# A change to a kernel

A Trainium2 kernel in raw Bass. Each change is traced through the code before it is run; then its result is given, and at the end why.

## The inputs

From the reference program:

~~~python
kernel_name = 'mk_flamingo_gated_d4_seqx_r8_2bd6b6'
~~~

The reference program's inputs, by name, type and shape:

~~~text
x: float32 [4, 512, 128]
ctx_1024: float32 [4, 77, 128]
mask_1x1xSxS2_ik0: int32 [1, 1, 512, 77]
g_xattn: float32 [4]
g_ffn: float32 [4]
L0_xattn_Wq: float32 [1024, 128]
L0_xattn_Wk: float32 [1024, 128]
L0_xattn_Wv: float32 [1024, 128]
L0_xattn_Wu: float32 [128, 1024]
L0_xattn_bu: float32 [128]
L0_xattn_qn_w: float32 [64]
L0_xattn_qn_b: float32 [64]
L0_xattn_kn_w: float32 [64]
L0_xattn_kn_b: float32 [64]
L0_ffn_W1: float32 [128, 512]
L0_ffn_b1: float32 [512]
L0_ffn_W2: float32 [512, 128]
L0_ffn_b2: float32 [128]
L1_xattn_gamma_media: float32 [128]
L1_xattn_beta_media: float32 [128]
L1_xattn_gamma_lat: float32 [128]
L1_xattn_beta_lat: float32 [128]
L1_xattn_Wq: float32 [128, 1024]
L1_xattn_bq: float32 [1024]
L1_xattn_Wkv: float32 [128, 2048]
L1_xattn_bkv: float32 [2048]
L1_xattn_Wo: float32 [1024, 128]
L1_xattn_bo: float32 [128]
L1_ffn_gate_w: float32 [128, 8]
L1_ffn_fc_w: float32 [8, 128, 512]
L1_ffn_proj_w: float32 [8, 512, 128]
L2_xattn_Wq: float32 [128, 128]
L2_xattn_Wkv: float32 [256, 128]
L2_xattn_Wo: float32 [128, 128]
L2_ffn_cn_w1: float32 [128, 128]
L2_ffn_cn_b1: float32 [128]
L2_ffn_cn_w2: float32 [128, 64]
L2_ffn_cn_b2: float32 [64]
L2_ffn_cn_w3: float32 [64, 32]
L2_ffn_cn_b3: float32 [32]
L2_ffn_cn_w4: float32 [32, 1]
L2_ffn_cn_b4: float32 [1]
L2_ffn_gc_w1: float32 [128, 64]
L2_ffn_gc_b1: float32 [64]
L2_ffn_gc_w2: float32 [64, 32]
L2_ffn_gc_b2: float32 [32]
L2_ffn_gc_w3: float32 [32, 1]
L2_ffn_gc_b3: float32 [1]
L2_ffn_adaptive_range: float32 [1]
L3_xattn_wq_w: float32 [128, 128]
L3_xattn_wq_b: float32 [128]
L3_xattn_wk_w: float32 [128, 128]
L3_xattn_wk_b: float32 [128]
L3_xattn_wv_w: float32 [128, 128]
L3_xattn_wv_b: float32 [128]
L3_xattn_wo_w: float32 [128, 128]
L3_xattn_wo_b: float32 [128]
L3_ffn_Wr: float32 [128, 8]
L3_ffn_br: float32 [8]
L3_ffn_W1: float32 [8, 128, 512]
L3_ffn_b1: float32 [8, 512]
L3_ffn_W2: float32 [8, 512, 128]
L3_ffn_b2: float32 [8, 128]
~~~

## The kernel

This version passes the check below. Parts that the changes do not touch are left out, as marked.

~~~python
from contextlib import ExitStack
import numpy as np
import concourse.bass as bass
from concourse import mybir
B, L, D = 4, 512, 128
PAIRS, NS = 2, 2
NT = L // 128
KEYS = 77
CHUNKS = 5
ROWS8 = 8 * KEYS
H0, DH0 = 16, 64
H1 = 8
# ... lines 13 to 19 left out
I32 = mybir.dt.int32
AX = mybir.AxisListType.X
# ... lines 22 to 34 stand in the diff
ROWS = [("b2_3", 128)]
BIASED = (0, 1, 2, 6)
PAD = 128
def columns(parts):
    at, out = 0, {}
# ... lines 40 to 44 left out
    def __init__(self, sem, known, it, name, order=None, credit=0):
        self.sem, self.known, self.it, self.credit = sem, known.setdefault(name, {}), it, credit
# ... lines 47 to 49 left out
    def mark(self, *event):
        self.n += 1
        assert event not in self.seen
        self.seen[event] = self.n
        return self.sem, 1
    def at(self, *event):
        return self.value(self.order.get(event, 1) + self.credit)
# ... lines 57 to 59 left out
S0, S1, T0, T1, G0, G1 = range(6)
# ... lines 61 to 70 left out
def schedule():
    big, turn, gen = Rotor(S0, S1), Rotor(T0, T1), Rotor(G0, G1)
    wide = Rotor(S0, S1, T0, T1)
    st = []
    def do(kind, *args):
        st.append((kind, args))
# ... lines 77 to 84 left out
    def norm(l, s):
# ... lines 86 to 98 left out
    def small_attention(l, between={}):
        units = [(s, hf, t) for s in range(NS) for t in range(NT) for hf in range(2)]
# ... lines 101 to 140 left out
    for n in range(len(tiles) + 2):
# ... lines 142 to 161 left out
        if 6 <= n < 10:
            do("values0", (n - 6) // 2, n % 2, gen(), gen())
        before = slot
# ... lines 165 to 172 stand in the diff
    do("ffn_out", 0, gen())
    norm(2, 0)
    norm_turn(1, 1)
    hidden(1, 1, 0)
    do("ffn_out", 1, gen())
    def values1(s):
        return [("values1", s, c, h) for c in (4, 0, 1, 2, 3) for h in range(2)]
    def spare(k):
        return G0 if k < half + 2 else G1
    units = [(s, h, t) for s in range(NS) for h in range(H1) for t in range(NT)]
    n, half = len(units), H1 * NT
# ... lines 184 to 191 stand in the diff
            do("softmax1", *units[k], k, st[-1][1][-1])
        if k == 3:
            norm_stats(2, 1)
        if k == 4:
            norm_apply(2, 1)
        if k == half // 4:
# ... lines 198 to 203 stand in the diff
            norm_stats(3, 0)
        if k == half + 10:
            norm_apply(3, 0)
        if 3 <= k < n + 3:
# ... lines 208 to 215 stand in the diff
        if k == half + 12:
            do("norm_turn", 3, 0, spare(k))
        if k == half + 13:
            do("logits", 3, 0, spare(k))
        if 0 <= k - half - 14 < 3:
# ... lines 221 to 225 left out
    def moe(l, s, between={}):
# ... lines 227 to 251 left out
        for half in range(2):
# ... lines 253 to 297 left out
def program(nc, dram, known):
# ... lines 299 to 301 left out
    with ExitStack() as ctx:
        def sb(name, shape, dt=F32):
            return ctx.enter_context(nc.sbuf_tensor(name, shape, dt))
        def signal(name, order=None, credit=0):
            signals[name] = Signal(ctx.enter_context(nc.semaphore(name)), known, it, name, order, credit)
            return signals[name]
        W = {}
# ... lines 309 to 316 left out
        vcols, nv = columns(VECS)
        vec = sb("vec", [128, nv])
        rcols, nr = columns(ROWS)
        rows = sb("rows", [E, nr])
        def V(name, i=0, p=128):
            a = vcols[name][0] + i
            return vec[0:p, a:a + 1]
# ... lines 324 to 331 left out
        moe = sb("moe", [128, 8192])
        centre = sb("centre", [128, 16])
        scaled = sb("scaled", [128, 16])
        gates_t = sb("gates_t", [128, 8])
        x = sb("x", [128, NS, NT, 128])
        ctx_pad = sb("ctx_pad", [128, NS, 2 * PAD + KEYS])
        mix0 = sb("mix0", [128, H0, 128])
        mix1 = sb("mix1", [128, H1, 128])
        gbias = sb("gbias", [128, len(BIASED), 128])
# ... lines 341 to 347 stand in the diff
        rs = sb("rs", [128, NS, 3, NT])
# ... lines 349 to 355 stand in the diff
        arenaD = sb("arenaD", [128, 5120])
        probs = sb("probs", [128, 4464])
        nmax = sb("nmax", [128, 4, 8])
# ... lines 359 to 365 stand in the diff
            pass
        parts_all = sb("parts", [128, 8 * L], mybir.dt.float32r)
        psum = ctx.enter_context(nc.psum_tensor("psum", [128, 8 * 512], F32))
        qT0 = [a[:, 0:4096].rearrange("p (m q) -> p m q", m=8) for a in (arenaA, moe)]
        sq = arenaC[:, 0:1024]
        qn = arenaC[:, 1024:3072].rearrange("p (i n) -> p i n", i=2)
        rot, cur = [qh, kh], kh
# ... lines 373 to 379 stand in the diff
        kbd = [arenaD[:, 1280 * s:1280 * s + 16 * KEYS].rearrange("p (h k) -> p h k", h=16) for s in range(NS)]
        vsum = [arenaD[:, 2560 + 720 * s:3280 + 720 * s].rearrange("p (c g n) -> p c g n", c=CHUNKS, g=2)
                for s in range(NS)]
        cmp = probs[:, 3696:3696 + 3 * NT * E * E].rearrange("p (n c) -> p n c", n=3)
        gT = arenaD[0:E, 4096:4096 + L]
# ... lines 385 to 396 left out
        row_probs = [probs[:, i * 589:(i + 1) * 589] for i in range(4)]
        def slot(i, cols=None, p=128, at=0, p0=0):
            base = 1024 * i if i < 2 else 2048 + 512 * (i - 2)
            cols = cols if cols is not None else (1024 if i < 2 else 512)
            return psum[p0:p0 + p, base + at:base + at + cols]
        def scores_of(i):
            return slot(i).rearrange("p (r c) -> p r c", r=2)[:, :, 0:4 * KEYS]
        loaded = {g: signal("loaded_" + g) for g, _ in W_GROUPS}
        held_dve = signal("held_dve")
# ... lines 406 to 412 stand in the diff
        bias_added = signal("bias_added")
        loaded_x = [signal(f"loaded_x{s}") for s in range(NS)]
        loaded_ctx = signal("loaded_ctx")
        stored = [signal(f"stored_{s}") for s in range(NS)]
# ... lines 417 to 420 left out
        centred_small = signal("centred_small")
        filled = [signal(f"filled_{i}") for i in range(6)]
        free = [signal(f"free_{i}", order=f"filled_{i}", credit=1) for i in range(6)]
# ... lines 424 to 433 left out
        hroot_ready = signal("hroot_ready")
        exp_ready = signal("exp_ready")
# ... lines 436 to 442 stand in the diff
        unit_max = signal("unit_max")
# ... lines 444 to 459 left out
        def reader_did(*event):
            for i in range(6):
                if event in known[f"filled_{i}"]:
                    return free[i].at(*event)
            return unknown(free[0], event)
        def need(eng, *names):
            for g in sorted({group_of[n] for n in names}):
                eng.wait_ge(loaded[g].sem, 16)
# ... lines 468 to 475 left out
        NSMALL = 3
        block = ctx.enter_context(nc.Block())
        @block.sync
        def _(sp):
# ... lines 480 to 482 left out
            def load_context(at):
# ... lines 484 to 486 left out
                sp.dma_start(ctx_rows[:].rearrange("p s d -> p (s d)"),
                             dram["ctx"][:, bass.ds(at * (NS * 128), NS * 128)]).then_inc(loaded_ctx.sem, 16)
            def pair_moves(pair, last):
                it[0] = pair
                sp.wait_ge(*tensor_did("proj", 0, 1, NT - 1))
                sp.dma_start(moe[:], dram["w_moe1"]).then_inc(loaded_moe.sem, 16)
                sp.wait_ge(*reader_did("out", 3, 1, E - 1))
                sp.dma_start(moe[:], dram["w_moe3"]).then_inc(loaded_moe.sem, 16)
# ... lines 495 to 497 left out
                for s in range(NS):
                    sp.wait_ge(*reader_did("out", 7, s, E - 1))
# ... lines 500 to 505 left out
            load_context(0)
# ... lines 507 to 513 stand in the diff
                pair_moves(pair, False)
            pair_moves(PAIRS - 1, True)
            it[0] = 0
            for s in range(NS):
                sp.wait_ge(stored[s].sem, 16 * PAIRS)
        @block.tensor
        def _(pe):
            used = [0] * 6
            def take(i):
                used[i] += 1
                pe.wait_ge(*free[i].value(used[i]))
            def read(i, *event):
                if event not in known[f"filled_{i}"]:
                    pe.wait_ge(*reader_did(*event))
            def mm(out, lhsT, rhs, start=True, stop=True, shared=False):
                return nc.tensor.matmul(out, lhsT, rhs, start=start, stop=stop, skip_group_check=shared)
            def fold():
                pe.wait_ge(loaded_folds[0].sem, 16)
                for g in range(2):
                    for m in range(4):
                        for r in range(2):
                            half = slice(64 * r, 64 * r + 64)
                            last = mm(psum[:, 512 * (2 * g + r) + 128 * m:512 * (2 * g + r) + 128 * m + 128],
                                      wv0[half, 4 * g + m, :], wu0[half, 4 * g + m, :])
                    last.then_inc(folded.sem, 1)
                pe.wait_ge(loaded_folds[1].sem, 16)
                for h in range(H1):
                    last = mm(psum[:, 2048 + 128 * h:2176 + 128 * h], wv1[:, h, :], wo1[:, h, :])
# ... lines 542 to 548 stand in the diff
            def norm_turn(l, s, i):
                pe.wait_ge(*xn_ready.at(l, s))
                take(i)
                for t in range(NT):
# ... lines 553 to 559 stand in the diff
                    heads = [n for n in range(8) if 128 * c - KEYS < KEYS * n < 128 * c + 128]
                    for n in heads:
                        a = PAD + 128 * c - KEYS * n
                        last = mm(slot(j, 128) if c == 4 else slot(i, 128, at=128 * c), ctx_pad[:, s, a:a + 128],
# ... lines 564 to 587 left out
            def scores(l, s, hf, t, i):
                if l == 0:
                    read(i, "tq", s, 3, 1)
                else:
                    pe.wait_ge(*(rotated.at(l, s) if l == 4 else reader_did("q", l, s)))
# ... lines 593 to 637 left out
            def project_tile(l, s, t, i):
# ... lines 639 to 642 left out
                mm(slot(i, 128), oT[:, s, t * 128:(t + 1) * 128], W[w]).then_inc(*filled[i].mark("proj", l, s, t))
            def hidden(l, s, e, f, i):
# ... lines 645 to 649 left out
                if in_parts(l, s, e):
# ... lines 651 to 657 left out
                    mm(slot(i, L), wl, xh, start=False).then_inc(*filled[i].mark("hid", l, s, e, f))
# ... lines 659 to 662 left out
                mm(slot(i, L), W[w][:, c:c + 128], xnT[:, s, :]).then_inc(*filled[i].mark("hid", l, s, e, f))
# ... lines 664 to 678 left out
            def media_turn(s, i):
                pe.wait_ge(*mn_ready.at(s))
                take(i)
                tr(slot(i, KEYS), mn[:, s, :], KEYS).then_inc(*filled[i].mark("media", s))
            def values1(s, c, h, i):
                read(i, "norm", 2, s)
# ... lines 685 to 711 stand in the diff
                for c in (range(4), (4,))[r]:
                    p = KEYS if c == 4 else 128
                    last = tr(slot(i, 128, p, 128 * (c % 4)), row_probs[k % 4][:, 128 * c:128 * c + p], 128)
# ... lines 715 to 747 left out
            def project_heads(l, s, i, j, k, n):
# ... lines 749 to 758 left out
                mm(slot(j, L), W[wq], xnT[:, s, :]).then_inc(*filled[j].mark("q", l, s))
                if l == 4:
                    take(k)
                    mm(slot(k, L), W[wqr], xnT[:, s, :]).then_inc(*filled[k].mark("qr", l, s))
# ... lines 763 to 766 left out
            def global_net(s, part, i):
# ... lines 768 to 774 left out
                pe.sem_inc(held_pe.sem, 1)
                lhs, p, q = ((W["gw1"], 128, 64), (W["gw2"], 64, 32), (W["gw3"], 32, 128))[part]
                mm(slot(i, 1, q), lhs[0:p, :], gl[0:p, s, part:part + 1]).then_inc(*filled[i].mark("g", s, part))
            def cycle(s, c, stage, half, i):
                src, q = (xnT if c == 0 else cur)[:, s, :], slice(256 * half, 256 * half + 256)
                if stage == 0 and c:
                    pe.wait_ge(*coup_ready.at(s, c - 1, half))
# ... lines 782 to 792 left out
                last.then_inc(*filled[i].mark("cy", s, c, stage, half))
            def cycle_out(s, i):
                pe.wait_ge(*coup_ready.at(s, 2, 1))
                take(i)
                for t in range(NT):
                    last = tr(slot(i, 128, at=128 * t), cur[:, s, t * 128:(t + 1) * 128], 128)
                last.then_inc(*filled[i].mark("cyo", s))
# ... lines 800 to 806 stand in the diff
            need(pe, "ident")
            pe.wait_ge(consts_ready.sem, 6)
            pe.wait_ge(loaded_small.sem, 16 * NSMALL)
# ... lines 810 to 817 left out
        def _(act):
            def f(out, in_, func, **kw):
                return nc.scalar.activation(out, in_, func, **kw)
            def norm_turn(l, s, i):
                act.wait_ge(*filled[i].at("norm", l, s))
# ... lines 823 to 826 left out
                last.then_inc(*free[i].mark("norm", l, s))
            def repeat_context(s):
# ... lines 829 to 833 left out
                f(ctx_again[:, s, ROWS8:], c[:, 0:128 * CHUNKS - ROWS8], ACT.Copy).then_inc(*context_set.mark(s))
            def values0(s, h, i, j):
                act.wait_ge(*filled[i].at("v0", s, h, 0))
                f(v0[s][:, h, 0:4, :].rearrange("p c e -> p (c e)"), slot(i), ACT.Copy).then_inc(*free[i].mark("v0", s, h, 0))
                act.wait_ge(*filled[j].at("v0", s, h, 1))
                f(v0[s][:, h, 4, :], slot(j, 128), ACT.Copy).then_inc(*free[j].mark("v0", s, h, 1))
# ... lines 840 to 846 left out
            def head_root(s, k):
# ... lines 848 to 850 left out
                f(hn[0:p, 2 + 2 * n, :], hn[0:p, 1 + 2 * n, :], ACT.Sqrt, scale=1.0 / DH0, bias=eps[0:p, :]).then_inc(*hroot_ready.mark(s, k))
            prev_sq = [None]
            def turn_queries(s, k, n, h, i):
# ... lines 854 to 857 left out
                if k == 4:
                    act.wait_ge(*kbd0_clear.at(s))
                    for r in range(2):
                        half, a, b = slice(64 * r, 64 * r + 64), vcols["kw"][0], vcols["kb"][0]
                        last = f(kbd0[s][half, 4 * h:4 * h + 4, r, :], src[half, :, :], ACT.Identity,
                                 scale=vec[half, a:a + 1], bias=vec[half, b:b + 1])
                else:
                    last = f(qT0[s][:, 4 * h:4 * h + 4, k * 128:(k + 1) * 128], src, ACT.Identity,
                             scale=scaled[:, 0:1], bias=scaled[:, 1:2])
                last.then_inc(*free[i].mark("tq", s, k, h))
            def exp(l, s, hf, t, i, k):
# ... lines 869 to 875 left out
                act.wait_ge(*reader_did("sc", l, s, hf, t))
                f(unit_probs[k % 4], unit_probs[k % 4], ACT.Exp).then_inc(*exp_ready.mark(l, s, hf, t))
            def turn_probs(l, s, hf, t, k, r, i):
# ... lines 879 to 881 left out
                f(out, src, ACT.Copy).then_inc(*free[i].mark("tp", l, s, hf, t, r))
# ... lines 883 to 890 left out
            def hidden(l, s, e, fi, i):
# ... lines 892 to 895 left out
                f((hid_after if (l, s) == (1, 1) else hid[:, (e + s) % 2])[:, fi, :], slot(i, L), func, **kw).then_inc(*free[i].mark("hid", l, s, e, fi))
            def split_tokens(l, s):
                if l == 7:
                    act.wait_ge(*tensor_did("proj", 6, 1, NT - 1))
                act.wait_ge(*reader_did("norm", l, s))
                f(token_parts[s][0], xnT[:, s, :], ACT.Copy).then_inc(*high_part.mark("tokens", l, s))
# ... lines 902 to 906 left out
            def media_turn(s, i):
                act.wait_ge(*filled[i].at("media", s))
                f(mnT[:, s, :], slot(i, KEYS), ACT.Identity, scale=V("gm"), bias=V("bm"))\
                    .then_inc(*free[i].mark("media", s))
            def values1(s, c, h, i):
                if h == 1:
                    return
# ... lines 914 to 933 stand in the diff
                    (pT[k % 4][0:KEYS, 4, :], slot(i, 128, KEYS))
                f(out, src, ACT.Copy).then_inc(*free[i].mark("tp1", s, h, t, r))
            def gates(l, s, part):
                if part:
                    return
                act.wait_ge(*reader_did("logits", l, s))
                f(gt[:, s, 1, :], gt[:, s, 0, :], ACT.Exp).then_inc(*gate_exp.mark(l, s))
# ... lines 941 to 950 left out
            def cycle(s, c, stage, half, i):
# ... lines 952 to 954 left out
                act.wait_ge(*filled[i].at("cy", s, c, stage, half))
                if stage == 3 and c:
                    act.wait_ge(*coup_ready.at(s, c - 1, half))
                if stage < 3:
                    last = f(net[:, 4 * s + stage, q], slot(i, 256), ACT.Gelu, bias=V(("cb1", "cb2", "cb3")[stage]))
                else:
                    last = f(net[:, 4 * s + 3, q], slot(i, 256), ACT.Tanh, scale=0.5, bias=scaled[:, 10:11])
                last.then_inc(*free[i].mark("cy", s, c, stage, half))
            parts = dict(norm_turn=norm_turn, repeat_context=repeat_context, head_norm=head_norm, head_root=head_root,
# ... lines 964 to 977 stand in the diff
            for g in range(2):
                act.wait_ge(folded.sem, g + 1)
                for r in range(2):
                    f(mix0[:, 8 * g:8 * g + 8, :].rearrange("p (m r) e -> p m r e", r=2)[:, :, r, :],
                      psum[:, 512 * (2 * g + r):512 * (2 * g + r) + 512].rearrange("p (m e) -> p m e", m=4), ACT.Copy)\
                        .then_inc(fold_kept.sem, 1)
            act.wait_ge(folded.sem, 3)
# ... lines 985 to 991 stand in the diff
                it[0] = pair
# ... lines 993 to 997 left out
        def _(pool):
# ... lines 999 to 1001 left out
                    .then_inc(*rstd_ready.mark(l, s, again))
# ... lines 1003 to 1008 stand in the diff
                pool.wait_ge(*reader_did("kv", l, s))
                nc.gpsimd.tensor_tensor(kbd[s], rot[s][:, 1, 0:KEYS].unsqueeze(1).broadcast_to([128, 16, KEYS]),
                                        W["block"].unsqueeze(2).broadcast_to([128, 16, KEYS]), ALU.mult)\
# ... lines 1012 to 1043 left out
        def _(dve):
# ... lines 1045 to 1050 left out
            def norm_stats(l, s):
# ... lines 1052 to 1059 left out
                dve.sem_inc(held_dve.sem, 1)
# ... lines 1061 to 1081 left out
            def media_norm(s):
# ... lines 1083 to 1085 left out
                dve.sem_inc(held_dve.sem, 1)
                link(v.bn_aggr(mmv[:, s, 0:2], mstat[:, s, :]))
                v.tensor_scalar(mmv[:, s, 2:3], mmv[:, s, 1:2], EPS, None, ALU.add).then_inc(*mvar_ready.mark(s))
                dve.wait_ge(*mrstd_ready.at(s))
                v.tensor_scalar(mn[:, s, :], ctx_rows[:, s, :], mmv[:, s, 0:1], mmv[:, s, 3:4],
                                ALU.subtract, ALU.mult).then_inc(*mn_ready.mark(s))
            def head_norm(s, k, i):
                p = KEYS if k == 4 else 128
                dve.wait_ge(*squares.at(s, k))
                v.tensor_reduce(hn[0:p, 1 + 2 * (TILES0.index((s, k)) % 2), :],
                                sq[0:p, :].rearrange("p (h d) -> p h d", h=16), AX, ALU.add).then_inc(*hsum_ready.mark(s, k))
# ... lines 1097 to 1106 left out
            def less_max(l, s, hf, t, i, k):
                dve.wait_ge(*filled[i].at("sc", l, s, hf, t))
                sc = scores_of(i).rearrange("p r (j k) -> p r j k", j=4)
                if l == 6:
                    m = mask[:, t * KEYS:(t + 1) * KEYS]
                    dve.sem_inc(held_dve.sem, 1)
# ... lines 1113 to 1117 left out
                v.tensor_reduce(nmax[:, k % 4, :], sc, AX, ALU.max, negate=True).then_inc(*unit_max.mark(l, s, hf, t))
# ... lines 1119 to 1123 left out
            def normalise(l, s, hf, t, k):
# ... lines 1125 to 1127 left out
                v.reciprocal(rsum[:, k % 4, 1, :], rsum[:, k % 4, 0, :]).then_inc(*rsum_ready.mark(l, s, hf, t))
# ... lines 1129 to 1169 left out
            def values1(s, c, h, i):
                if h == 0:
                    return
# ... lines 1173 to 1189 stand in the diff
            def mix_values1(s, h, t, k, i):
                if (s, h, t) == (NS - 1, H1 - 1, 0):
                    scale_row(NS * H1 * NT - 1)
            def logits(l, s, i):
# ... lines 1194 to 1202 left out
                v.tensor_tensor(out, lg, mx.unsqueeze(2).broadcast_to([128, NT, E]), ALU.add).then_inc(*free[i].mark("logits", l, s))
# ... lines 1204 to 1245 left out
            def split_tokens(l, s):
                dve.wait_ge(*high_part.at("tokens", l, s))
                high, low = token_parts[s]
                v.tensor_tensor(low, xnT[:, s, :], high.bitcast(F32), ALU.subtract).then_inc(*low_part.mark("tokens", l, s))
# ... lines 1250 to 1257 left out
            def gate_bias(s, i):
                dve.wait_ge(*filled[i].at("gb", s))
                xs = x[:, s, :, :].rearrange("p t d -> p (t d)")
                v.tensor_tensor(xs, slot(i, L), xs, ALU.add).then_inc(*free[i].mark("gb", s))
                dve.wait_ge(*free[i].at("gb", s))
            def project_heads(l, s, i, j, k, n):
# ... lines 1264 to 1266 left out
                if l == 4:
                    v.tensor_tensor(kk, slot(i, KEYS), W["cos"][:, 0:KEYS], ALU.mult)
                    link(v.tensor_tensor(rt[:, 1, 128:128 + KEYS], slot(i, KEYS, at=KEYS), W["sin"][:, 0:KEYS], ALU.mult))
                    v.tensor_tensor(kk, kk, rt[:, 1, 128:128 + KEYS], ALU.add).then_inc(*free[i].mark("kv", l, s))
                else:
                    v.tensor_scalar(kk, slot(i, KEYS), V("kb3"), None, ALU.add).then_inc(*free[i].mark("kv", l, s))
                dve.wait_ge(*filled[j].at("q", l, s))
                if l == 4:
                    v.tensor_tensor(rt[:, 0, :], slot(j, L), W["cos"], ALU.mult).then_inc(*free[j].mark("q", l, s))
# ... lines 1276 to 1278 left out
                    v.tensor_tensor(rt[:, 1, :], slot(k, L), W["sin"], ALU.mult).then_inc(*free[k].mark("qr", l, s))
                    dve.wait_ge(*free[k].at("qr", l, s))
                    v.tensor_tensor(rt[:, 0, :], rt[:, 0, :], rt[:, 1, :], ALU.add).then_inc(*rotated.mark(l, s))
# ... lines 1282 to 1292 left out
            def global_net(s, part, i):
                if part == 0:
                    dve.wait_ge(*reader_did("norm", 5, s))
                    link(v.tensor_reduce(gl[:, s, 4:5], xnT[:, s, :], AX, ALU.add))
                    v.tensor_scalar(gl[:, s, 0:1], gl[:, s, 4:5], 1.0 / L, None, ALU.mult).then_inc(*mean_ready.mark(s))
                if part == 3:
                    dve.wait_ge(*reader_did("g", s, 2))
                    link(v.tensor_scalar(gl[:, s, 5:6], gl[:, s, 3:4], scaled[:, 12:13], 0.1, ALU.mult, ALU.add))
            def couple(s, c, half, i):
# ... lines 1302 to 1304 left out
                dve.wait_ge(*reader_did("cy", s, c, 3, half))
# ... lines 1306 to 1312 left out
                    dve.wait_ge(*free[i].at("cy", s, c, 4, 0))
                v.tensor_tensor(cur[:, s, q], src, th, ALU.add).then_inc(*coup_ready.mark(s, c, half))
# ... lines 1315 to 1321 stand in the diff
            v.memset(eps[:], EPS)
            v.memset(low[:], NEG).then_inc(consts_ready.sem, 1)
            v.memset(arenaB[:], 0.0).then_inc(consts_ready.sem, 1)
            dve.wait_ge(loaded_small.sem, 16 * NSMALL)
# ... lines 1326 to 1338 stand in the diff
                w3 = W[w].rearrange("p (h d) -> p h d", h=16)
                v.tensor_reduce(centre[:], w3, AX, ALU.add).then_inc(centring.sem, 1)
                dve.wait_ge(centring.sem, 3 * n + 1)
                v.tensor_scalar(centre[:], centre[:], -1.0 / DH0, None, ALU.mult).then_inc(centring.sem, 1)
                dve.wait_ge(centring.sem, 3 * n + 2)
                v.tensor_tensor(w3, w3, centre[:].unsqueeze(2).broadcast_to([128, 16, DH0]), ALU.add)\
                    .then_inc(centring.sem, 1)
# ... lines 1346 to 1364 stand in the diff
                    if kind in parts:
                        parts[kind](*args)
# ... lines 1367 to 1372 left out
def kernel(**inputs):
# ... lines 1374 to 1383 left out
    def rows_by_tile(w):
        return w.reshape(-1, 128, w.shape[-1]).transpose(1, 0, 2).reshape(128, -1)
    def same(v):
        return _np.tile(v.reshape(1, -1), (128, 1))
# ... lines 1388 to 1401 left out
    before = _np.broadcast_to((_np.arange(8)[None, :] < _np.arange(8)[:, None]).astype(_np.float32).reshape(1, 64), (128, 64))
    block = (heads[:, None] // 8 == _np.arange(16)[None, :]).astype(_np.float32)
    row = _np.arange(128)[:, None, None] + 128 * _np.arange(5)[None, :, None]
    own_head = (row // 77 == _np.arange(8)[None, None, :]).astype(_np.float32).reshape(128, 40)
    w = {
# ... lines 1407 to 1413 stand in the diff
        "wo2": a["L2_xattn_Wo"].T,
        "cw1": a["L2_ffn_cn_w1"], "cw2": padded(a["L2_ffn_cn_w2"], 128), "cw3": padded(a["L2_ffn_cn_w3"], 128),
        "cw4": padded(_np.tile(a["L2_ffn_cn_w4"], (1, 128))), "gw1": a["L2_ffn_gc_w1"], "gw2": padded(a["L2_ffn_gc_w2"]),
        "gw3": padded(_np.tile(a["L2_ffn_gc_w3"], (1, 128))),
# ... lines 1418 to 1439 left out
    at = columns(ROWS)[0]
    rws[:, at["b2_3"][0]:at["b2_3"][0] + 128] = a["L3_ffn_b2"]
    mask = a["mask_1x1xSxS2_ik0"].reshape(NT, 128, KEYS).transpose(1, 0, 2).reshape(128, NT * KEYS)
    arrays = {
        "x": a["x"].reshape(B * NT, 128, D).transpose(1, 0, 2).reshape(128, -1),
        "ctxT": a["ctx_1024"].transpose(2, 0, 1).reshape(D, -1),
        "ctx": a["ctx_1024"].transpose(1, 0, 2).reshape(KEYS, -1),
# ... lines 1447 to 1452 stand in the diff
    }
    for g, parts in W_GROUPS:
        arrays["w_" + g] = _np.concatenate([w[n] for n, _ in parts], 1)
    arrays = {k: _np.ascontiguousarray(v) for k, v in arrays.items()}
# ... lines 1457 to 1466 left out
~~~

## The check

Each version is built for the chip and then run in the instruction-level simulator with its race detector on. The run must end, and the outputs must be finite and agree with the reference within bounds. A version can fail by a data race, a semaphore race, a deadlock, NaN or inf, wrong values, a read of memory that it has not written, or a refusal by the build. The simulator fills memory that was never written with NaN and refuses most reads of bytes that still belong to an earlier tile.

## Change 1, to the kernel above

~~~diff
--- before.py
+++ after.py
@@ -22,13 +22,12 @@
 W_FIRST = [("ident", 128), ("own_head", 40), ("wk0", 1024)]
 W_SECOND = [("wq0", 1024)]
 W_REST0 = [("f0a", 512), ("f0b", 512), ("bias", 512)]
-W_L1 = [("wq1", 1024), ("wk1", 1024)]
 W_MOE = [("fc", 4096), ("pj", 4096)]
 W_L2 = [("wq2", 128), ("wqr2", 128), ("wk2", 128), ("wkr2", 128), ("wv2", 128), ("wo2", 128),
         ("cw1", 128), ("cw2", 128), ("cw3", 128), ("cw4", 128), ("gw1", 64), ("gw2", 32), ("gw3", 128),
         ("twist", 128), ("cos", 512), ("sin", 512), ("block", 16), ("before", 64), ("gate1", 8)]
 W_L3 = [("wq3", 128), ("wk3", 128), ("wv3", 128), ("wo3", 128), ("gate3", 8)]
-W_GROUPS = [("first", W_FIRST), ("second", W_SECOND), ("rest0", W_REST0), ("l1", W_L1), ("l2", W_L2), ("l3", W_L3)]
+W_GROUPS = [("first", W_FIRST), ("second", W_SECOND), ("rest0", W_REST0), ("l2", W_L2), ("l3", W_L3)]
 VECS = [("qw", 1), ("qb", 1), ("kw", 1), ("kb", 1), ("b1_0", 4), ("gm", 1), ("bm", 1), ("gl", 1), ("bl", 1),
         ("bq1", 8), ("bk1", 8), ("bv1", 8), ("vb3", 1), ("br3", 8), ("cb1", 1), ("cb2", 1), ("cb3", 1), ("cb4", 1), ("gb1", 1),
         ("gb2", 1), ("gb3", 1), ("ar", 1), ("qb3", 1), ("kb3", 1), ("b1_3", 32), ("g", 8)]
@@ -165,8 +164,6 @@
     for s in range(NS):
         do("media_norm", s)
     small_attention(0, {2: (lambda: do("media_turn", 0, gen()), lambda: do("media_turn", 1, gen())),
-                        3: (lambda: do("media_keys1", 0, 0, gen()), lambda: do("media_keys1", 0, 1, gen())),
-                        4: (lambda: do("media_keys1", 1, 0, gen()), lambda: do("media_keys1", 1, 1, gen())),
                         15: (lambda: norm_turn(1, 0),), 16: (lambda: hidden(1, 0, 0, 0),), 17: (lambda: hidden(1, 0, 0, 1),),
                         18: (lambda: hidden(1, 0, 0, 2),), 19: (lambda: hidden(1, 0, 0, 3),)})
     norm(1, 1)
@@ -184,8 +181,8 @@
     norm_turn(2, 0)
     for step in values1(0):
         do(*step, gen())
+    do("shifts1", 0, gen())
     do("queries1", 0, 0, gen())
-    do("keys1", 0, 0, gen())
     for k in range(n + 5):
         if k < n:
             do("scores1", *units[k], big())
@@ -198,6 +195,8 @@
             do("norm_turn", 2, 1, spare(k))
         if 0 <= k - half // 4 - 4 < 10:
             do(*values1(1)[k - half // 4 - 4], spare(k))
+        if k == half // 4 + 14:
+            do("shifts1", 1, spare(k))
         if k == half + 3:
             do("heads_out", 0, G1)
         if k == half + 9:
@@ -208,8 +207,6 @@
             do("mix_values1", *units[k - 3], k - 3, (G1, G0)[units[k - 3][0]])
         if k % NT == 0 and k + NT < n:
             do("queries1", *units[k + NT][:2], spare(k))
-        if k % NT == 1 and k + NT - 1 < n:
-            do("keys1", *units[k + NT - 1][:2], spare(k))
         if 2 <= k < n + 2:
             for r in range(2):
                 do("turn_probs1", *units[k - 2], k - 2, r, turn())
@@ -341,7 +338,8 @@
         ctx_again = sb("ctx_again", [128, NS, 128 * CHUNKS])
         ctx_rows = sb("ctx_rows", [KEYS, NS, 128])
         xn = sb("xn", [128, NS, NT, 128])
-        xnT = sb("xnT", [128, NS, L])
+        seen1 = sb("seen1", [128, NS, L + KEYS + 1])
+        xnT, mnT = seen1[:, :, 0:L], seen1[:, :, L:L + KEYS]
         stat = sb("stat", [128, NS, NT, 6])
         mv = sb("mv", [128, NS, NT, 2])
         ve = sb("ve", [128, NS, 2, NT])
@@ -349,7 +347,6 @@
         mstat = sb("mstat", [KEYS, NS, 6])
         mmv = sb("mmv", [KEYS, NS, 4])
         mn = sb("mn", [KEYS, NS, 128])
-        mnT = sb("mnT", [128, NS, KEYS])
         hn = sb("hn", [128, 5, 16])
         arenaA = sb("arenaA", [128, 5120])
         arenaB = sb("arenaB", [128, 5 * L])
@@ -359,7 +356,9 @@
         rsum = sb("rsum", [128, 4, 2, 8])
         qh = sb("qh", [128, 2, L])
         kh = sb("kh", [128, 2, L])
-        kmedia = sb("kmedia", [128, NS, H1, KEYS])
+        cross1 = sb("cross1", [128, H1, 128])
+        turns1 = sb("turns1", [128, 3, H1])
+        shift1 = sb("shift1", [128, NS, NT, H1])
         gt = sb("gt", [128, NS, 8, NT * E])
         gl = sb("gl", [128, NS, 8])
         with nc.sbuf_tensor("arenaC", [128, 8 * L], F32) as arenaC:
@@ -373,7 +372,8 @@
         W["fc"], W["pj"] = moe[:, 0:4096], moe[:, 4096:8192]
         own_head = W["own_head"].rearrange("p (c h) -> p c h", h=8)
         v0 = [a.rearrange("p (g c e) -> p g c e", g=2, c=CHUNKS) for a in (arenaD[:, 0:1280], moe[:, 5376:6656])]
-        wv0, wu0, wv1, wo1, bv1 = [moe[:, 1024 * i:1024 * i + 1024].rearrange("p (m c) -> p m c", m=8) for i in range(5)]
+        wv0, wu0, wv1, wo1, wq1, wk1, bv1, bq1 = [moe[:, 1024 * i:1024 * i + 1024].rearrange("p (m c) -> p m c", m=8)
+                                                  for i in range(8)]
         W["wv1"] = mix1[:, :, :].rearrange("p h e -> p (h e)")
         kbd0_flat = [probs[:, 2464:2464 + 16 * KEYS], moe[:, 4096:4096 + 16 * KEYS]]
         kbd0 = [a.rearrange("p (m r k) -> p m r k", m=8, r=2) for a in kbd0_flat]
@@ -406,7 +406,7 @@
         held_pe = signal("held_pe")
         loaded_moe = signal("loaded_moe")
         loaded_small = signal("loaded_small")
-        loaded_folds = [signal(f"loaded_folds{i}") for i in range(2)]
+        loaded_folds = [signal(f"loaded_folds{i}") for i in range(3)]
         folded = signal("folded")
         fold_kept = signal("fold_kept")
         spread = signal("spread")
@@ -436,7 +436,8 @@
         rsum_ready = signal("rsum_ready")
         probs_ready = signal("probs_ready")
         probs1_ready = signal("probs1_ready")
-        nmax_ready = signal("nmax_ready")
+        least_ready = signal("least_ready")
+        exp1_ready = signal("exp1_ready")
         kbd0_clear = signal("kbd0_clear")
         sums_set = signal("sums_set")
         context_set = signal("context_set")
@@ -507,7 +508,7 @@
             sp.dma_start(vec[:], dram["vec"]).then_inc(loaded_small.sem, 16)
             sp.dma_start(rows[:], dram["rows"]).then_inc(loaded_small.sem, 16)
             sp.dma_start(mask[:], dram["mask"]).then_inc(loaded_small.sem, 16)
-            for i in range(2):
+            for i in range(3):
                 sp.dma_start(moe[:, 2048 * i:2048 * i + 2048], dram[f"w_folds{i}"]).then_inc(loaded_folds[i].sem, 16)
             load_x(1, 0)
             with sp.Fori(0, PAIRS - 1) as pair:
@@ -542,7 +543,19 @@
                 last.then_inc(folded.sem, 1)
                 pe.wait_ge(spread.sem, 1)
                 for h in range(H1):
-                    last = mm(slot(G0, 128), bv1[:, h, :], wo1[:, h, :], start=h == 0, stop=h == H1 - 1)
+                    mm(slot(G0, 128), bv1[:, h, :], wo1[:, h, :], start=h == 0, stop=h == H1 - 1)
+                pe.wait_ge(loaded_folds[2].sem, 16)
+                pe.wait_ge(loaded_small.sem, 16 * NSMALL)
+                for h in range(H1):
+                    mm(slot(G0, 1, at=128 + h), wk1[:, h, :], V("bq1", h))
+                    mm(slot(G0, 1, at=136 + h), wq1[:, h, :], V("bk1", h))
+                    last = mm(slot(G0, 1, at=144 + h), bq1[:, h, :], V("bk1", h))
+                last.then_inc(folded.sem, 1)
+                for h in range(H1):
+                    if h == 4:
+                        last.then_inc(folded.sem, 1)
+                        pe.wait_ge(fold_kept.sem, 1)
+                    last = mm(slot(G1, 128, at=128 * h) if h < 4 else psum[:, 128 * h - 512:128 * h - 384], wq1[:, h, :], wk1[:, h, :])
                 last.then_inc(folded.sem, 1)
             def tr(out, in_, p):
                 return nc.tensor.transpose(out, in_, ident[0:p, 0:p])
@@ -553,7 +566,7 @@
                     last = tr(slot(i, 128, at=128 * t), xn[:, s, t, :], 128)
                 last.then_inc(*filled[i].mark("norm", l, s))
             def values0(s, h, i, j):
-                pe.wait_ge(fold_kept.sem, 6)
+                pe.wait_ge(fold_kept.sem, 8)
                 take(i)
                 take(j)
                 for c in range(CHUNKS):
@@ -685,27 +698,22 @@
                 take(i)
                 lhs, p = (mnT[:, s, :], KEYS) if c == 4 else (xnT[:, s, c * 128:(c + 1) * 128], 128)
                 mm(slot(i, 512, p), lhs, W["wv1"][:, 512 * h:512 * h + 512]).then_inc(*filled[i].mark("v1", s, c, h))
-            def media_keys1(s, h, i):
-                need(pe, "wk1")
-                read(i, "media", s)
-                take(i)
-                for m in range(4):
-                    c = 128 * (4 * h + m)
-                    last = mm(slot(i, KEYS, at=KEYS * m), W["wk1"][:, c:c + 128], mnT[:, s, :])
-                last.then_inc(*filled[i].mark("km1", s, h))
+            def shifts1(s, i):
+                read(i, "norm", 2, s)
+                take(i)
+                for t in range(NT):
+                    last = mm(slot(i, H1, at=H1 * t), xnT[:, s, t * 128:(t + 1) * 128], turns1[:, 1, :])
+                last.then_inc(*filled[i].mark("shift", s))
             def queries1(s, h, i):
                 take(i)
-                mm(slot(i, L), W["wq1"][:, 128 * h:128 * h + 128], xnT[:, s, :]).then_inc(*filled[i].mark("q1", s, h))
-            def keys1(s, h, i):
-                take(i)
-                mm(slot(i, L), W["wk1"][:, 128 * h:128 * h + 128], xnT[:, s, :]).then_inc(*filled[i].mark("k1", s, h))
+                mm(slot(i, L), cross1[:, h, :], xnT[:, s, :]).then_inc(*filled[i].mark("q1", s, h))
             def scores1(s, h, t, i):
                 read(i, "q1", s, h)
-                read(i, "k1", s, h)
+                read(i, "media", s)
                 take(i)
                 q = qh[:, h % 2, t * 128:(t + 1) * 128]
-                mm(slot(i, L), q, kh[:, h % 2, :])
-                mm(slot(i, KEYS, at=512), q, kmedia[:, s, h, :]).then_inc(*filled[i].mark("s1", s, h, t))
+                mm(slot(i, L), q, xnT[:, s, :])
+                mm(slot(i, KEYS, at=512), q, mnT[:, s, :]).then_inc(*filled[i].mark("s1", s, h, t))
             def turn_probs1(s, h, t, k, r, i):
                 pe.wait_ge(*probs1_ready.at(s, h, t))
                 take(i)
@@ -800,7 +808,7 @@
             parts = dict(norm_turn=norm_turn, values0=values0, queries0=queries0, turn_queries=turn_queries,
                          scores=scores, turn_probs=turn_probs, mix_values=mix_values, mix_tile=mix_tile,
                          project_tile=project_tile, turn_heads=turn_heads, hidden=hidden, ffn_out=ffn_out, expert_out=expert_out, media_turn=media_turn,
-                         values1=values1, media_keys1=media_keys1, queries1=queries1, keys1=keys1,
+                         values1=values1, shifts1=shifts1, queries1=queries1,
                          scores1=scores1, turn_probs1=turn_probs1, mix_values1=mix_values1, logits=logits,
                          turn_gates=turn_gates, gate_bias=gate_bias, project_heads=project_heads, global_net=global_net,
                          cycle=cycle, cycle_out=cycle_out)
@@ -914,20 +922,13 @@
                 p = KEYS if c == 4 else 128
                 act.wait_ge(*filled[i].at("v1", s, c, h))
                 f(v1[s][0:p, c, 512 * h:512 * h + 512], slot(i, 512, p), ACT.Copy).then_inc(*free[i].mark("v1", s, c, h))
-            def media_keys1(s, h, i):
-                act.wait_ge(*filled[i].at("km1", s, h))
-                for m in range(4):
-                    last = f(kmedia[:, s, 4 * h + m, :], slot(i, KEYS, at=KEYS * m), ACT.Identity,
-                             bias=V("bk1", 4 * h + m))
-                last.then_inc(*free[i].mark("km1", s, h))
             def queries1(s, h, i):
                 act.wait_ge(*filled[i].at("q1", s, h))
-                f(qh[:, h % 2, :], slot(i, L), ACT.Identity, scale=float(128 ** -0.5), bias=scaled[:, 2 + h:3 + h])\
-                    .then_inc(*free[i].mark("q1", s, h))
+                f(qh[:, h % 2, :], slot(i, L), ACT.Identity, bias=turns1[:, 0, h:h + 1]).then_inc(*free[i].mark("q1", s, h))
             def softmax1(s, h, t, k, i):
-                act.wait_ge(*nmax_ready.at(s, h, t))
-                f(row_probs[k % 4], slot(i, 589), ACT.Exp, bias=nmax[:, k % 4, 0:1], accum_out=rsum[:, k % 4, 0, 0:1])\
-                    .then_inc(*free[i].mark("s1", s, h, t))
+                act.wait_ge(*least_ready.at(s, h, t))
+                f(row_probs[k % 4], row_probs[k % 4], ACT.Exp, scale=-1.0, bias=nmax[:, k % 4, 0:1], accum_out=rsum[:, k % 4, 0, 0:1])\
+                    .then_inc(*exp1_ready.mark(s, h, t))
             def turn_probs1(s, h, t, k, r, i):
                 act.wait_ge(*filled[i].at("tp1", s, h, t, r))
                 out, src = (pT[k % 4][:, 0:4, :].rearrange("p c q -> p (c q)"), slot(i)) if r == 0 else \
@@ -964,14 +965,14 @@
                          turn_queries=turn_queries, exp=exp,
                          turn_probs=turn_probs, values0=values0, turn_heads=turn_heads, hidden=hidden, media_turn=media_turn,
                          split_tokens=split_tokens, split_weights=split_weights,
-                         values1=values1, media_keys1=media_keys1, queries1=queries1, softmax1=softmax1,
+                         values1=values1, queries1=queries1, softmax1=softmax1,
                          turn_probs1=turn_probs1, gates=gates, global_net=global_net, cycle=cycle)
             def load(*groups):
                 for g in groups:
                     act.dma_start(group_tiles[g][:], dram["w_" + g]).then_inc(loaded[g].sem, 16)
             load("first", "second")
             act.wait_ge(loaded_small.sem, 16 * NSMALL)
-            load("rest0", "l1", "l2", "l3")
+            load("rest0", "l2", "l3")
             a = vcols["g"][0]
             f(gates_t[:, :], vec[:, a:a + 8], ACT.Tanh).then_inc(gates_tanh.sem, 1)
             act.wait_ge(consts_ready.sem, 6)
@@ -985,7 +986,11 @@
             for n in range(2):
                 f(mix1[:, 4 * n:4 * n + 4, :].rearrange("p m e -> p (m e)"), psum[:, 2048 + 512 * n:2560 + 512 * n], ACT.Copy)\
                     .then_inc(fold_kept.sem, 1)
-            act.wait_ge(fold_kept.sem, 6)
+            act.wait_ge(folded.sem, 5)
+            f(cross1[:, 0:4, :].rearrange("p h c -> p (h c)"), slot(G1), ACT.Copy, scale=-float(128 ** -0.5)).then_inc(fold_kept.sem, 1)
+            act.wait_ge(folded.sem, 6)
+            f(cross1[:, 4:8, :].rearrange("p h c -> p (h c)"), psum[:, 0:512], ACT.Copy, scale=-float(128 ** -0.5)).then_inc(fold_kept.sem, 1)
+            act.wait_ge(fold_kept.sem, 8)
             for i in (S0, S1, T0, T1, G1):
                 act.sem_inc(free[i].sem, 1)
             with act.Fori(0, PAIRS) as pair:
@@ -1003,6 +1008,8 @@
             def norm_again(l, s):
                 norm_stats(l, s, True)
             def clear_keys0(s):
+                if s == 1:
+                    pool.wait_ge(folded.sem, 6)
                 nc.gpsimd.memset(kbd0_flat[s], 0.0).then_inc(*kbd0_clear.mark(s))
             def project_heads(l, s, i, j, k, n):
                 need(pool, "block")
@@ -1173,17 +1180,22 @@
                 p = KEYS if c == 4 else 128
                 dve.wait_ge(*filled[i].at("v1", s, c, h))
                 v.tensor_copy(v1[s][0:p, c, 512 * h:512 * h + 512], slot(i, 512, p)).then_inc(*free[i].mark("v1", s, c, h))
-            def keys1(s, h, i):
-                dve.wait_ge(*filled[i].at("k1", s, h))
-                v.tensor_scalar(kh[:, h % 2, :], slot(i, L), V("bk1", h), None, ALU.add).then_inc(*free[i].mark("k1", s, h))
+            def shifts1(s, i):
+                dve.wait_ge(*filled[i].at("shift", s))
+                v.tensor_tensor(shift1[:, s, :, :], slot(i, NT * H1).rearrange("p (t h) -> p t h", t=NT),
+                                turns1[:, 2, :].unsqueeze(1).broadcast_to([128, NT, H1]), ALU.add).then_inc(*free[i].mark("shift", s))
+                dve.wait_ge(*free[i].at("shift", s))
             def softmax1(s, h, t, k, i):
                 dve.wait_ge(*filled[i].at("s1", s, h, t))
-                v.tensor_reduce(nmax[:, k % 4, 0:1], slot(i, 589), AX, ALU.max, negate=True).then_inc(*nmax_ready.mark(s, h, t))
+                v.tensor_tensor_reduce(row_probs[k % 4], slot(i, 589), shift1[:, s, t, h:h + 1].broadcast_to([128, 589]),
+                                       1.0, 3.0e38, ALU.add, ALU.min, nmax[:, k % 4, 0:1]).then_inc(*free[i].mark("s1", s, h, t))
+                dve.wait_ge(*free[i].at("s1", s, h, t))
+                dve.sem_inc(*least_ready.mark(s, h, t))
                 if k:
                     scale_row(k - 1)
             def scale_row(k):
                 s, h, t = k // (H1 * NT), k // NT % H1, k % NT
-                dve.wait_ge(*reader_did("s1", s, h, t))
+                dve.wait_ge(*exp1_ready.at(s, h, t))
                 link(v.reciprocal(rsum[:, k % 4, 1, 0:1], rsum[:, k % 4, 0, 0:1]))
                 v.tensor_scalar(row_probs[k % 4], row_probs[k % 4], rsum[:, k % 4, 1, 0:1], None, ALU.mult)\
                     .then_inc(*probs1_ready.mark(s, h, t))
@@ -1315,7 +1327,7 @@
             parts = dict(norm_stats=norm_stats, norm_again=norm_again, norm_apply=norm_apply, media_norm=media_norm,
                          head_norm=head_norm, head_scale=head_scale, less_max=less_max, normalise=normalise,
                          mix_values=mix_values, mix_tile=mix_tile, heads_out=heads_out, project_tile=project_tile, ffn_out=ffn_out, cycle_out=cycle_out, expert_out=expert_out,
-                         values1=values1, keys1=keys1, softmax1=softmax1,
+                         values1=values1, shifts1=shifts1, softmax1=softmax1,
                          mix_values1=mix_values1, split_tokens=split_tokens, split_weights=split_weights,
                          logits=logits, gates=gates, turn_gates=turn_gates, gate_bias=gate_bias,
                          project_heads=project_heads, global_net=global_net, couple=couple)
@@ -1326,13 +1338,11 @@
             v.tensor_scalar(mask[:], mask[:], 0, None, ALU.is_equal).then_inc(consts_ready.sem, 1)
             a = vcols["qw"][0]
             v.tensor_scalar(scaled[:, 0:2], vec[:, a:a + 2], 0.125, None, ALU.mult).then_inc(centred_small.sem, 1)
-            a = vcols["bq1"][0]
-            v.tensor_scalar(scaled[:, 2:10], vec[:, a:a + 8], float(128 ** -0.5), None, ALU.mult).then_inc(centred_small.sem, 1)
             v.tensor_scalar(scaled[:, 10:11], V("cb4"), 0.5, None, ALU.mult).then_inc(centred_small.sem, 1)
             v.tensor_scalar(scaled[:, 11:12], V("gb3"), 0.5, None, ALU.mult).then_inc(centred_small.sem, 1)
             v.tensor_scalar(scaled[:, 12:13], V("ar"), 0.7, None, ALU.mult).then_inc(centred_small.sem, 1)
             v.tensor_scalar(scaled[:, 13:14], V("ar"), 0.3, None, ALU.mult).then_inc(centred_small.sem, 1)
-            dve.wait_ge(centred_small.sem, 6)
+            dve.wait_ge(centred_small.sem, 5)
             dve.sem_inc(consts_ready.sem, 1)
             for n, w in enumerate(("wk0", "wq0")):
                 need(dve, w)
@@ -1346,19 +1356,23 @@
                 dve.wait_ge(centring.sem, 3 * n + 3)
                 dve.sem_inc(centred.sem, 1)
             a = vcols["bv1"][0]
-            v.tensor_copy(bv1[:, :, :], vec[:, a:a + 8].unsqueeze(2).broadcast_to([128, 8, 128])).then_inc(spread.sem, 1)
+            v.tensor_copy(bv1[:, :, :], vec[:, a:a + 8].unsqueeze(2).broadcast_to([128, 8, 128]))
+            a = vcols["bq1"][0]
+            v.tensor_copy(bq1[:, :, :], vec[:, a:a + 8].unsqueeze(2).broadcast_to([128, 8, 128])).then_inc(spread.sem, 1)
             dve.wait_ge(gates_tanh.sem, 1)
             dve.wait_ge(consts_ready.sem, 6)
             need(dve, "bias")
             dve.wait_ge(folded.sem, 4)
             b2 = W["bias"][:, 256:384]
             v.tensor_tensor(b2, slot(G0, 128), b2, ALU.add).then_inc(spread.sem, 1)
-            dve.wait_ge(spread.sem, 2)
+            v.tensor_scalar(turns1[:, :, :].rearrange("p n h -> p (n h)"), slot(G0, 24, at=128), -float(128 ** -0.5), None, ALU.mult)\
+                .then_inc(spread.sem, 1)
+            dve.wait_ge(spread.sem, 3)
             for n, l in enumerate(BIASED):
                 last = v.tensor_scalar(gbias[:, n, :], W["bias"][:, 128 * n:128 * n + 128], gates_t[:, l:l + 1], None, ALU.mult)
             last.then_inc(spread.sem, 1)
             dve.sem_inc(free[G0].sem, 1)
-            dve.wait_ge(spread.sem, 3)
+            dve.wait_ge(spread.sem, 4)
             with dve.Fori(0, PAIRS) as pair:
                 it[0] = pair
                 for kind, args in steps:
@@ -1407,7 +1421,6 @@
         "ident": _np.eye(128, dtype=_np.float32), "own_head": own_head,
         "wq0": a["L0_xattn_Wq"].T, "wk0": a["L0_xattn_Wk"].T,
         "f0a": a["L0_ffn_W1"], "f0b": rows_by_tile(a["L0_ffn_W2"]),
-        "wq1": a["L1_xattn_Wq"], "wk1": a["L1_xattn_Wkv"][:, :1024],
         "bias": _np.concatenate([same(a[n]) for n in ("L0_xattn_bu", "L0_ffn_b2", "L1_xattn_bo", "L3_xattn_wo_b")], 1),
         "gate1": a["L1_ffn_gate_w"],
         "wq2": a["L2_xattn_Wq"].T, "wqr2": a["L2_xattn_Wq"][swap].T, "wk2": wk2.T, "wkr2": wk2[swap].T, "wv2": wv2.T,
@@ -1447,6 +1460,7 @@
         "vec": _np.concatenate([vecs[n] for n, _ in VECS], 1),
         "rows": rws, "mask": mask,
         "w_folds0": _np.concatenate([rows_by_tile(a["L0_xattn_Wv"]), rows_by_tile(a["L0_xattn_Wu"].T)], 1),
+        "w_folds2": _np.concatenate([rows_by_tile(a["L1_xattn_Wq"].T), rows_by_tile(a["L1_xattn_Wkv"][:, :1024].T)], 1),
         "w_folds1": _np.concatenate([rows_by_tile(a["L1_xattn_Wkv"][:, 1024:].T), rows_by_tile(a["L1_xattn_Wo"])], 1),
         "w_moe1": _np.concatenate([experts_in(a["L1_ffn_fc_w"]), rows_by_tile(a["L1_ffn_proj_w"].reshape(-1, 128))], 1),
         "w_moe3": _np.concatenate([experts_in(a["L3_ffn_W1"]), rows_by_tile(a["L3_ffn_W2"].reshape(-1, 128))], 1),
~~~

### Trace

1. Hunks, in order.
- Group `l1` (2048 columns) leaves `W_GROUPS`.
- Schedule: the four `media_keys1` steps and all `keys1` steps go. `shifts1(0)` comes before `queries1(0,0)`, and `shifts1(1)` at k = 22.
- SBUF: `xnT` and `mnT` become views of `seen1`. `kmedia` goes; `cross1`, `turns1` and `shift1` come.
- `moe` is cut into eight 1024-column parts, and a third DMA fills columns 4096:6144.
- PE fold: 24 one-column matmuls in G0, then eight cross products in G1 and bank 0. `folded` ends at 6.
- PE loop: `shifts1`, `queries1` with `cross1`, `scores1` against `xnT`/`mnT`.
- ACT: `softmax1` runs in place; two more `fold_kept` increments make 8.
- Pool waits `folded` 6 for s = 1.
- DVE: `tensor_tensor_reduce`, `least_ready`, `exp1_ready`; `centred_small` 5; `spread` 4.
- Host: `w_folds2`.

2. Algebra. `rows_by_tile(Wq.T)` gives `wq1[:, h, :]` = [head dim, input]. `mm(.., wq1, wk1)` is Wq_h Wk_hᵀ, [query input, key input]. With that as lhsT, `queries1` gives [key input, token]. Column 128+h is Wk·bq, 136+h is Wq·bk, and 144+h is bq·bk on every partition. Read as 24 columns at 128, they fill `turns1` rows 0, 1, 2 in that order. `cross1` and `turns1` both carry -128^-0.5, so the scores are negated. The minimum is then minus the true maximum, and `scale=-1.0, bias=nmax` gives exp(score - max). The values agree.

3. Space, per partition. Removed: 8192 + 616 (`mnT`) + 4928 (`kmedia`) = 13736 B. Added: 4096 + 96 + 256 + 624 (`seen1` beyond `xnT`) = 5072 B. The total shrinks.

4. Fold counts. `folded`: two g trips, 2; value product, 3; turns, 4; at h = 4 `last` is still the h = 3 matmul, 5; end, 6. `fold_kept`: four copies, two mix1 copies, two cross copies, 8. `spread`: spreads 1, b2 2, turns1 3, gbias 4. `centred_small`: 1 + 4 = 5, matching the wait. All agree.

5. PSUM in the fold. G0 is bank 6, G1 bank 7. h = 4..7 write `psum[:, 0:512]`, bank 0. Could ACT still be reading bank 0? Its first copy (g = 0, r = 0) is the one that reads it, and `pe.wait_ge(fold_kept.sem, 1)` waits for just that. While PE writes bank 0, ACT may read banks 1 to 5 or 7. DVE reads bank 6 after `folded` 4, and PE has left that bank by then.
The one-column matmuls use start in a bank that holds the bias sum. The Trainium skill's PSUM page says the first-matmul flag clears written-bits, not data, and the bias group is finished. The sum survives.

6. Does the fold hang? PE needs `spread` 1, which DVE gives before its wait on `folded` 4. PE needs `fold_kept` 1, which ACT gives once `folded` is 1. `loaded_small` comes from DMAs that SP issues ahead of the folds. There is no cycle.

7. Overlays in `moe`. The memset of `kbd0_flat[1]`, 4096:5328, now lies over `wq1` and part of `wk1`. `pool.wait_ge(folded.sem, 6)` orders it after the last reader. On the second trip the value is still 6 and it passes. `v0[1]`, 5376:6656, lies over `wk1` and `bv1`; it is written by ACT after its own wait on `fold_kept` 8. `bv1` and `bq1` (6144:8192) are beyond all three DMAs. The first spread has no increment, but the VectorE queue is strict FIFO and the second one's increment covers it.

8. First reads of new names. `cross1`: PE passes `fold_kept` 8 in `values0`, long before `queries1`. `turns1`: DVE waits `spread` 3 before its loop, and PE and ACT reach it only after DVE signals from inside the loop.
`mnT`: removing `media_keys1` removes `read(i, "media", s)`. Is `values1` with c = 4 bare? It waits for reader "norm" 2, an ACT increment later on the same FIFO queue than `media_turn`; where that event shares the slot, `take` waits for it. `scores1` has its own media read. The suspicion closes there.

9. Slots. Four gen() calls leave `small_attention`, and one replaces one before the loop, so the rotation keeps its parity. `shifts1(1)` at k = 22 uses `spare(22)` = G0. `values1(1)` ends at k = 21, and `queries1` comes at 20 and 24. `mix_values1` holds G1 until k = 34, and G0 only from 35.

10. Unit loop, k = 0. PE fills S0. DVE reads 589 columns, writes `row_probs[0]` and `nmax[:,0]`, marks free, waits for that free value, and then `sem_inc(least_ready)`. ACT exponentiates in place. The DVE wait makes the bare increment a true completion signal.
k = 4: DVE overwrites `row_probs[0]`. Have the transposes of unit 0 been read? They were issued at k = 2, ahead of `scores1(4)`; matmuls complete in program order, and DVE waits for filled s1 of unit 4. ACT's exp of unit 0 was awaited by `scale_row(0)` at k = 1. `rsum[0]` was read by the reciprocal there, and `link` follows it.
k = 63: `scale_row(62)` runs in `softmax1(63)`. `scale_row(63)` runs in `mix_values1` of (1,7,0), unit 60, also at k = 63 and after the softmax step. `turn_probs1` of unit 63 comes at k = 65.

11. Hang in the loop? `scale_row(k-1)` needs exp k-1, which needs `least_ready` k-1, already given. PE's `take` of S for k needs DVE's free of k-2, and its transposes of k-2 need `scale_row(k-2)`, made in `softmax1(k-1)`. No ring forms.

12. Lifetimes. `xnT[:, 0]` is rewritten by `norm_turn(3, 0)` at k = 44; its last score matmul is k = 31 on PE, and ACT writes only after PE's transpose is filled. `qh[(h+1)%2]` was last read by head h-1, issued before the query matmul whose fill ACT awaits. `shift1` stays on DVE, with a wait after it is written.

13. Operands. `tensor_tensor_reduce` takes one PSUM input and one SBUF broadcast with step 0, within the one-PSUM-input limit; the output is fp32 SBUF, and 3.0e38 fits in fp32. Its builder signature is not shown and the Trainium skill does not say. A Copy with a negative scale is an ordinary affine scale. Hidden lines might still name `wq1` or use `moe`.

14. Weighing. No fault was found. The riskiest new access is DVE's write of `row_probs[k % 4]` where ACT wrote before; `dve.wait_ge(*filled[i].at("s1", s, h, t))` closes it, together with PE order. What remains is the unseen builder call and the omitted lines. The forecast is that the version passes.

Verdict before the run: it passes the check (chance of passing: 84 in 100).

### Result

The version passed the check.

## Why change 1 passed

A near version failed with a data race:

~~~text
RaceCondition: Single-core race (core 0)
WRITE(moe) without proper synchronization with prior op READ(moe) which is PE instruction #57, but this WRITE is only synchronized with PE instructions through #56.
Prior Instruction I-160 :  PE Matmult out=[dt.float32@psum_set+3584:[[4096, 128], [1, 128]]] in=[dt.float32@moe_set+5120:[[8192, 128], [1, 128]], dt.float32@moe_set+4096:[[8192, 128], [1, 128]]] start_tensor_calc=True stop_tensor_calc=True tile_size=(128, 128) tile_position=(0, 0) 
Current Instruction I-8155 :  PL Memset out=[dt.float32@moe_set+4096:[[8192, 128], [1, 1232]]] mode=Const constant=0  update:S[kbd0_clear]++1
~~~

From that version to this one:

~~~diff
--- before.py
+++ after.py
@@ -1009,4 +1009,6 @@
                 norm_stats(l, s, True)
             def clear_keys0(s):
+                if s == 1:
+                    pool.wait_ge(folded.sem, 6)
                 nc.gpsimd.memset(kbd0_flat[s], 0.0).then_inc(*kbd0_clear.mark(s))
             def project_heads(l, s, i, j, k, n):
~~~

The easiest break is the reuse of `moe`. The change makes columns 4096:6144 into `wq1` and `wk1`. `kbd0_flat[1]` is `moe[:, 4096:4096 + 16 * KEYS]`, columns 4096:5328, and Pool clears it. The last readers of those columns are now the eight cross products, which PE issues after the fourth `folded` increment.

The near version's message fits. 16 head products, 8 value products, 8 bias products and 24 one-column products make 56 PE matmuls. #57 is the h = 0 cross product: output at 3584 (`G1`), inputs at 5120 (`wk1`) and 4096 (`wq1`). The memset at 4096 with 1232 columns was ordered only through #56. #56 carries the increment to 4, for which DVE waits, so Pool likely learned of it through DVE. Before the change the last fold matmul was the bias product, and it carried that increment; the old order sufficed.

`pool.wait_ge(folded.sem, 6)` waits for the increment on the last cross product. Matmuls complete in program order by the Trainium skill's TensorE page, so all eight reads are over. On ACT, `act.wait_ge(fold_kept.sem, 8)` does the same for `v0[1]`, columns 5376:6656. The rule that an overwrite must be ordered after the last read comes from the message.

The trace in hindsight. The forecast was right. Step 7 decided it: it put the memset at 4096:5328 over `wq1` and part of `wk1`, and closed it with `pool.wait_ge(folded.sem, 6)`. The recounted totals hold: `folded` 6, `fold_kept` 8, `spread` 4, 13736 B removed, 5072 B added. Step 14 ranked the `row_probs` write as riskiest; the near run shows that the `moe` overlay needed its wait too, and step 7 had covered it. Step 13 left the `tensor_tensor_reduce` signature open; the pass settles that the build and simulator accept the call. Steps 13 and 14 left omitted lines open, and no fault in them met the check. Behaviour on a chip was not run.

To carry over. When setup data and late setup reads are added to a buffer that the main loop reuses, find the new last reader of each overlaid range and check that every engine that overwrites it is ordered after that reader, not only after an earlier one.
